# A change to a kernel

A Trainium2 kernel in raw Bass. Each change is traced through the code before it is run; then its result is given, and at the end why.

## The inputs

From the reference program:

~~~python
kernel_name = 'mk_perceiver_d1_seqx_r4_9c0083'
~~~

The reference program's inputs, by name, type and shape:

~~~text
x: float32 [2, 256, 256]
ctx_1024: float32 [2, 4096, 256]
L0_xattn_w_q: float32 [256, 1024]
L0_xattn_w_k: float32 [256, 1024]
L0_xattn_w_v: float32 [256, 1024]
L0_xattn_w_o: float32 [1024, 256]
L0_attn_Wq: float32 [256, 1024]
L0_attn_Wkv: float32 [256, 2048]
L0_attn_Wo: float32 [1024, 256]
L0_attn_pre_proj: float32 [16, 16]
L0_attn_post_proj: float32 [16, 16]
L0_attn_mem_k: float32 [16, 16, 64]
L0_attn_mem_v: float32 [16, 16, 64]
L0_ffn_w_gate: float32 [768, 256]
L0_ffn_w_up: float32 [768, 256]
L0_ffn_w_down: float32 [256, 768]
~~~

## The kernel

This version passes the check below. Parts that the changes do not touch are left out, as marked.

~~~python
from contextlib import ExitStack
import concourse.bass as bass
from concourse import mybir
F32 = mybir.dt.float32
F32R = mybir.dt.float32r
ALU = mybir.AluOpType
ACT = mybir.ActivationFunctionType
X = mybir.AxisListType.X
P = 128
BATCH, SEQ, D = 2, 256, 256
CTX = 4096
HEADS, DH = 16, 64
INNER = HEADS * DH
TOK_TILES = BATCH * SEQ // P
QT = SEQ // P
DC = D // P
PAIRS = HEADS // 2
# ... lines 18 to 26 left out
    def sem(self, name):
        return self.stack.enter_context(self.nc.semaphore(name))
def wait_past(eng, sem, value):
    if not isinstance(value, int) or value > 0:
        eng.wait_ge(sem, value)
NORMALISED = 3 * TOK_TILES
def normalise_rows(dve, x, out, stats, moments, chain, inverse_std):
    n = 0
    for t in range(TOK_TILES):
        dve.bn_stats(stats[:, t, :], x[:, t, :]).then_inc(chain, 1)
    n += TOK_TILES
    dve.wait_ge(chain, n)
    for t in range(TOK_TILES):
        dve.bn_aggr(moments[:, t, :], stats[:, t, :]).then_inc(chain, 1)
    n += TOK_TILES
    dve.wait_ge(inverse_std, 3)
    for t in range(TOK_TILES):
        dve.tensor_scalar(out[:, t, :], x[:, t, :], moments[:, t, 0:1], moments[:, t, 1:2],
                          ALU.subtract, ALU.mult).then_inc(chain, 1)
    assert n + TOK_TILES == NORMALISED
def invert_std(pool, moments, power, chain, inverse_std):
    pool.memset(power[:, :], -0.5).then_inc(inverse_std, 1)
    pool.wait_ge(chain, 2 * TOK_TILES)
# ... lines 50 to 52 left out
def cross_attention(nc, x, ctx_in, w_q, w_k, w_v, w_o, x_res, ident):
    CHUNK = 512
    STEPS = CTX // CHUNK
    KT = CHUNK // P
    LOAD = 4
    LOADS = CTX // P // LOAD
    HALF = CTX // P // 2
# ... lines 60 to 62 left out
    with ExitStack() as stack:
# ... lines 64 to 76 left out
        xn = prob_sum[:, 0, :].rearrange("p (t d) -> p t d", t=TOK_TILES)
        xnT = r.sbuf("xnT", [P, DC, BATCH * SEQ])
        stats = r.sbuf("stats", [P, TOK_TILES, 6])
        moments = r.sbuf("moments", [P, TOK_TILES, 2])
        power = r.sbuf("power", [P, TOK_TILES])
# ... lines 82 to 86 left out
        step_max = r.sbuf("step_max", [P, QT, 2, STEPS])
        row_max = r.sbuf("row_max", [P, QT, 2])
        neg_max = r.sbuf("neg_max", [P, QT, P])
# ... lines 90 to 158 left out
        def pairs_of_batch(eng, b, body):
            body(b * PAIRS, b, 0, 0)
            with eng.Fori(0, PAIRS // 2 - 1) as k:
# ... lines 162 to 167 left out
        def context_high(act, n):
            act.wait_ge(ctxT_made, n + 1)
            for c, bank in enumerate(context_banks(n)):
                act.activation(ctxT_hi[:, c, n % LOADS * CHUNK:(n % LOADS + 1) * CHUNK], bank, ACT.Copy
                               ).then_inc(ctx_high, 1)
        def context_low(dve, n):
            keys = slice(n % LOADS * CHUNK, (n % LOADS + 1) * CHUNK)
            for c, bank in enumerate(context_banks(n)):
                dve.wait_ge(ctx_high, DC * n + c + 1)
                dve.tensor_tensor(ctxT_lo[:, c, keys], bank, ctxT_hi[:, c, keys].bitcast(F32), ALU.subtract
                                  ).then_inc(ctx_low, 1)
        def next_group(b, i, j):
            last_pair = isinstance(i, int) and i == PAIRS - 1 and b < BATCH - 1
# ... lines 181 to 189 left out
        def _(sp):
            def load_weights(i):
                widths = (PAIR, PAIR, PAIR if isinstance(i, int) and i == PAIRS - 1 else 2 * PAIR)
                for n, (w, width) in enumerate(zip((w_q, w_k, w_v), widths)):
                    sp.dma_start(w_raw[:, :, n * PAIR:n * PAIR + width],
                                 w[:, bass.ds(i * PAIR, width)].rearrange("(c p) n -> p c n", p=P)
                                 ).then_inc(w_loaded, 16)
            sp.dma_start(x_res[:, :, :], x_tiles).then_inc(x_loaded, 16)
            for b in range(BATCH):
                for n in range(b * LOADS, (b + 1) * LOADS):
                    slot, before = slot_of(n)
                    if before > 0:
                        sp.wait_ge(ctxT_made, load_before(n) + 1)
                    tiles = slice(n % LOADS * LOAD, (n % LOADS + 1) * LOAD)
                    sp.dma_start(rows_of(n), ctx_tiles[b, :, tiles, :]).then_inc(ctx_loaded[slot], 16)
                    if n == SLOTS - 1:
                        load_weights(0)
                def body(it, b, i, parity):
                    wait_past(sp, w_low, it)
                    wait_past(sp, wq_copied, it)
                    if not is_first(it):
                        load_weights(i)
                    wait_past(sp, y_made, it)
                    sp.dma_start(wo_pair[:, :], w_o[bass.ds(i * P, P), :]).then_inc(wo_loaded, 16)
                pairs_of_batch(sp, b, body)
        @block.gpsimd
        def _(pool):
            pool.memset(ident[:, :], 0.0).then_inc(ident_made, 1)
            pool.wait_ge(ident_made, 1)
            pool.affine_select(out=ident[:, :], in_=ident[:, :], compare_op=ALU.not_equal, fill=1.0, base=0,
# ... lines 220 to 229 left out
            def body(it, b, i, parity):
# ... lines 231 to 234 left out
                for j in range(STEPS):
                    keys = slice(j * CHUNK, (j + 1) * CHUNK)
                    pool.wait_ge(k_staged, STEPS * it + j + 1)
                    pool.wait_ge(k_high, 2 * (STEPS * it + j) + 2)
                    pool.tensor_tensor(k_split[0:DH, B, keys], k_staged_b[j % 2], k_split[DH:P, B, keys].bitcast(F32),
# ... lines 240 to 242 left out
            for b in range(BATCH):
                pairs_of_batch(pool, b, body)
        @block.scalar
        def _(act):
# ... lines 247 to 251 left out
            def copy_v(b, i, parity, j):
                for m, half, for_next in v_pieces(b, i, parity, j):
# ... lines 254 to 258 left out
                    own = v_near[:, tiles, :] if half == parity else v_far[:, half, tiles, :]
                    act.activation(own, src[:, :, 0:PAIR], ACT.Copy).then_inc(v_copied, 1)
            def body(it, b, i, parity):
# ... lines 262 to 264 left out
                for h in (A, B):
                    for half in (0, DH):
                        act.activation(q_twice[half:half + DH, h, :], v_ps[h * DH:(h + 1) * DH, 0:SEQ],
                                       ACT.Copy).then_inc(q_high, 1)
                for j in range(STEPS + 1):
                    if j < STEPS:
                        keys = slice(j * CHUNK, (j + 1) * CHUNK)
                        act.wait_ge(k_made, STEPS * it + j + 1)
                        ps = k_ps[j % 2]
                        act.activation(k_split[0:DH, A, keys], ps[0:DH, :], ACT.Copy).then_inc(k_high, 1)
                        act.activation(k_split[DH:P, B, keys], ps[DH:P, :], ACT.Copy).then_inc(k_high, 1)
# ... lines 276 to 278 left out
                    if j > 0:
                        keys = slice((j - 1) * CHUNK, j * CHUNK)
                        act.wait_ge(k_high, 2 * (STEPS * it + j))
                        act.activation(k_ones[0:DH, A, keys], k_split[0:DH, A, keys].bitcast(F32), ACT.Copy
                                       ).then_inc(k_copied, 1)
                        act.activation(k_ones[DH:P, B, keys], k_split[DH:P, B, keys].bitcast(F32), ACT.Copy
# ... lines 285 to 306 left out
            for b in range(BATCH):
# ... lines 308 to 317 left out
        def _(dve):
# ... lines 319 to 326 left out
            def add_output(before, b):
                dve.wait_ge(y_made, before + 1)
                dst = x_res[:, b * QT:(b + 1) * QT, :]
                dve.tensor_tensor(dst, dst, out_ps[:, :].rearrange("p (t d) -> p t d", t=QT), ALU.add
                                  ).then_inc(y_added, 1)
            def body(it, b, i, parity):
# ... lines 333 to 340 left out
                for j in range(STEPS + 1):
                    if j < STEPS:
                        keys = slice(j * CHUNK, (j + 1) * CHUNK)
# ... lines 344 to 346 left out
                        dve.tensor_tensor(k_split[DH:P, A, keys], ps[0:DH, :], k_split[0:DH, A, keys].bitcast(F32),
# ... lines 348 to 379 left out
                half = KT * SEQ // 2
                dve.tensor_tensor(prob_sum[:, :, 0:half], prob_sum[:, :, 0:half], prob_sum[:, :, half:2 * half],
# ... lines 382 to 387 left out
            for b in range(BATCH):
# ... lines 389 to 395 left out
            divide(BATCH * PAIRS - 1)
            add_output(BATCH * PAIRS - 1, BATCH - 1)
        @block.tensor
        def _(pe):
            mm = pe.matmul
            pe.wait_ge(ident_made, 2)
            def transpose_context(n):
# ... lines 403 to 408 left out
                for t in range(LOAD):
                    for c in range(DC):
                        last = pe.transpose(context_banks(n)[c][:, t * P:(t + 1) * P],
                                            rows_of(n)[:, t, c * P:(c + 1) * P], ident[:, :])
                last.then_inc(ctxT_made, 1)
            def transpose_x():
                pe.wait_ge(norm_chain, NORMALISED)
                for c in range(DC):
                    for t in range(TOK_TILES):
                        last = pe.transpose(k_ps[c][:, t * P:(t + 1) * P], xn[:, t, c * P:(c + 1) * P], ident[:, :])
                    last.then_inc(xT_made, 1)
            def project_q(it, b):
                pe.wait_ge(wq_copied, it + 1)
                for c in range(DC):
                    last = mm(v_ps[:, 0:SEQ], wq_pair[:, c, :], xnT[:, c, b * SEQ:(b + 1) * SEQ],
# ... lines 424 to 427 left out
            def project_k(it, j):
                passes = passes_of()
                for n, (w, s, c) in enumerate(passes):
                    last = mm(k_ps[j % 2][:, :], w[:, c, 0:PAIR], s[:, c, j * CHUNK:(j + 1) * CHUNK],
                              start=(n == 0), stop=(n == len(passes) - 1))
                last.then_inc(k_made, 1)
            def project_v(it, b, i, parity, j, tiles=None):
# ... lines 435 to 439 left out
                for (m, half, for_next), t in todo:
# ... lines 441 to 447 left out
                    tile = half * HALF + j * V_TILES + t
                    for n, (w, s, c) in enumerate(passes):
                        last = mm(v_bank(m)[:, t * 2 * PAIR:t * 2 * PAIR + width], s[:, c, tile * P:(tile + 1) * P],
# ... lines 451 to 453 left out
            def scores_for_max(it, j):
                keys = slice(j * CHUNK, (j + 1) * CHUNK)
                for h in (A, B):
# ... lines 457 to 461 left out
                    for qt in range(QT):
                        last = mm(scores[h][:, qt, :], q_twice[:, h, qt * P:(qt + 1) * P], k_split[:, h, keys],
                                  start=True, stop=True)
                    last.then_inc(pre_made, 1)
            def scores_by_keys(it, j, h):
                if j > 0:
                    pe.wait_ge(exp_done, 2 * (STEPS * it + j - 1) + h + 1)
                for t in range(KT):
                    keys = slice((j * KT + t) * P, (j * KT + t + 1) * P)
                    out = flat_scores[h][:, t * SEQ:(t + 1) * SEQ]
                    mm(out, k_split[:, h, keys], q_twice[:, h, :], start=True, stop=False)
                    last = mm(out, k_ones[:, h, keys], q_low_max[:, h, :], start=False, stop=True)
                last.then_inc(scores_made, 1)
            def product_with_v(it, b, i, parity, j):
# ... lines 476 to 478 left out
                for t in range(KT):
                    half, tile = (j * KT + t) // HALF, (j * KT + t) % HALF
                    v = v_near[:, tile, :] if half == parity else v_far[:, 1 - parity, tile, :]
                    for h in (A, B):
                        last = mm(out_ps[h * DH:(h + 1) * DH, SEQ:2 * SEQ], v[:, h * DH:(h + 1) * DH],
# ... lines 484 to 486 left out
            def sum_over_keys(it):
                pe.wait_ge(fold_done, 2 * it + 2)
                for h in (A, B):
                    last = mm(out_ps[h * DH:(h + 1) * DH, 0:SEQ], ones[:, :], prob_sum[:, h, 0:SEQ],
                              start=True, stop=True)
                last.then_inc(den_made, 1)
            def project_output(it):
                pe.wait_ge(outT_ready, it + 1)
                pe.wait_ge(wo_loaded, 16 * (it + 1))
                for qt in range(QT):
                    last = mm(out_ps[:, qt * D:(qt + 1) * D], outT[:, qt * P:(qt + 1) * P], wo_pair[:, :],
                              start=True, stop=True)
                last.then_inc(y_made, 1)
            def body(it, b, i, parity):
# ... lines 501 to 528 left out
                for qt in range(QT):
                    last = pe.transpose(k_ps[0][:, qt * P:(qt + 1) * P], neg_max[:, qt, :], ident[:, :])
# ... lines 531 to 547 left out
            for b in range(BATCH):
# ... lines 549 to 555 left out
            sum_over_keys(BATCH * PAIRS - 1)
            project_output(BATCH * PAIRS - 1)
MEM = 16
KEYS = MEM + SEQ
ROWS = P // HEADS
GPS = 2
STEP_ROWS = GPS * ROWS
SA_STEPS = SEQ // STEP_ROWS
RING = 3
LOW = -3.0e38
PADDED = MEM + SEQ
SECOND = P // STEP_ROWS - 1
TAIL = KEYS - 2 * P
TAIL_ROWS = 32
# ... lines 570 to 580 left out
def load_ffn_weight(sp, dst, w, loaded):
    sp.dma_start(dst.rearrange("p (t i) -> p t i", t=w.shape[0] // P),
# ... lines 583 to 609 left out
def transpose_weight(pe, w, row_tiles, k, out, ident):
    width = FF * D // P // row_tiles
    c, t = k // row_tiles, k % row_tiles
    return pe.transpose(out, w[:, t * width + c * P:t * width + (c + 1) * P], ident[:, :])
def self_attention(nc, w_q, w_kv, w_o, pre_proj, post_proj, mem_k, mem_v, w_gate, w_up, hidden_wT,
                   x_res, ident):
    with ExitStack() as stack:
        r = Resources(nc, stack)
        LATE = SEQ - SECOND * STEP_ROWS
        shared = r.sbuf("shared", [P, HEADS * (SEQ + LATE)])
        wq_sb = shared[:, 0:DC * INNER].rearrange("p (c n) -> p c n", c=DC)
        wkv_sb = shared[:, DC * INNER:3 * DC * INNER].rearrange("p (c n) -> p c n", c=DC)
        mixed = [shared[:, 0:HEADS * SEQ].rearrange("p (k i) -> p k i", k=HEADS),
                 shared[:, HEADS * SEQ:].rearrange("p (k i) -> p k i", k=HEADS)]
        wide = r.sbuf("wide", [P, HEADS * SEQ])
        hidden_w = [wide[:, n * FF * D // P:(n + 1) * FF * D // P] for n in (GATE, UP)]
        mixed_tail = r.sbuf("mixed_tail", [BATCH * TAIL_ROWS, HEADS, STEP_ROWS])
# ... lines 627 to 629 left out
        xn = normed[:, 0:TOK_TILES * D].rearrange("p (t d) -> p t d", t=TOK_TILES)
        xnT = r.sbuf("xnT2", [P, DC, BATCH * PADDED + TAIL_ROWS - TAIL])
        xnT_tokens = xnT[:, :, 0:BATCH * PADDED].rearrange("p c (b n) -> p c b n", b=BATCH)[:, :, :, MEM:PADDED]
        outT = normed[:, :].rearrange("p (k i) -> p k i", k=PAIRS)
        stats = r.sbuf("stats2", [P, TOK_TILES, 6])
        moments = r.sbuf("moments2", [P, TOK_TILES, 2])
        power = r.sbuf("power2", [P, TOK_TILES])
        q_sb = r.sbuf("q_sb", [P, PAIRS, BATCH * SEQ])
        kT = r.sbuf("kT", [P, PAIRS, BATCH, KEYS])
        v_sb = r.sbuf("v_sb", [P, TOK_TILES, INNER])
        v_tail = r.sbuf("v_tail", [BATCH * TAIL_ROWS, INNER])
        memk_sb = r.sbuf("memk_sb", [P, 2, DH])
        dots_sb = r.sbuf("dots_sb", [P, HEADS, KEYS])
        grouped = r.sbuf("grouped", [P, 2, P // ROWS, KEYS])
        expd = r.sbuf("expd", [P, RING, GPS, KEYS])
        proj_sb = r.sbuf("proj_sb", [HEADS, 2, HEADS])
        spread = r.sbuf("spread", [HEADS, P])
        same_row = r.sbuf("same_row", [P, ROWS])
        rep = r.sbuf("rep", [P, 2, HEADS])
        kron = r.sbuf("kron", [P, 2, HEADS, ROWS])
# ... lines 650 to 652 left out
        weighted = r.sbuf("weighted", [P, ROWS])
# ... lines 654 to 658 left out
        bank = [r.psum(f"bank{n}", [P, 2, 512]) for n in range(4)]
# ... lines 660 to 672 left out
        padded = r.sem("padded")
        memv_in = r.sem("memv_in")
        kron_made = r.sem("kron_made")
        kron_chain = r.sem("kron_chain")
        memk_made = r.sem("memk_made")
        memk_copied = r.sem("memk_copied")
        proj_made = r.sem("proj_made")
# ... lines 680 to 686 stand in the diff
        neg_done = r.sem("neg_done")
        exp_done = r.sem("exp_done2")
        tail_zero = r.sem("tail_zero")
        inv_done = r.sem("inv_done")
        kron_done = r.sem("kron_done")
        post_made = r.sem("post_made")
        mixed_by_act = r.sem("mixed_by_act")
        mixed_by_dve = r.sem("mixed_by_dve")
        out_made = r.sem("out_made")
        out_copied = r.sem("out_copied")
        y_made = r.sem("y_made2")
        y_added = r.sem("y_added2")
        Q, K, V = range(3)
# ... lines 700 to 706 stand in the diff
                return [ring.rearrange("p (g c) -> p g c", g=GPS)[:, :, at:end]]
            return [ring[:, at:end].unsqueeze(1), bank[3][:, 1, at:end].unsqueeze(1)]
        def mix_group(n, g, keys):
            places = mix_places(n, 0, keys)
            return places[0][:, g, :] if len(places) == 1 else places[g][:, 0, :]
# ... lines 712 to 724 stand in the diff
            sp.dma_start(wq_sb, w_q.rearrange("(c p) n -> p c n", p=P)).then_inc(wq_in, 16)
            sp.dma_start(wkv_sb, w_kv.rearrange("(c p) n -> p c n", p=P)).then_inc(wkv_in, 16)
            sp.dma_start(proj_sb[:, 0, :], pre_proj).then_inc(small_in, 16)
            sp.dma_start(proj_sb[:, 1, :], post_proj).then_inc(small_in, 16)
            for pair in range(PAIRS):
                sp.dma_start(memk_sb[pair * MEM:(pair + 1) * MEM, :, :],
                             mem_k[2 * pair:2 * pair + 2].rearrange("h m d -> m h d")).then_inc(small_in, 16)
            for n, w in ((GATE, w_gate), (UP, w_up)):
                load_ffn_weight(sp, hidden_w[n], w, hidden_in)
# ... lines 734 to 747 stand in the diff
                    for m in range(BATCH):
                        sp.dma_start(v_sb[0:MEM, m * QT, :].rearrange("m (h d) -> m h d", h=HEADS),
                                     mem_v.rearrange("h m d -> m h d")).then_inc(memv_in, 16)
        @block.gpsimd
        def _(pool):
            pool.memset(xnT[:, :, :], 0.0).then_inc(padded, 1)
            pool.memset(spread[:, :], 1.0).then_inc(consts, 1)
            for n in range(GPS):
                for c in range(STEP_ROWS):
                    pool.memset(columns[:, n, c:c + 1], float(c - n * ROWS)).then_inc(consts, 1)
            pool.wait_ge(consts, 1 + GPS * STEP_ROWS)
            pool.affine_select(out=spread[:, :], in_=spread[:, :], compare_op=ALU.is_ge, fill=0.0, base=0,
                               pattern=[[1, P]], channel_multiplier=-ROWS).then_inc(consts, 1)
            pool.wait_ge(consts, 2 + GPS * STEP_ROWS)
            pool.affine_select(out=spread[:, :], in_=spread[:, :], compare_op=ALU.is_ge, fill=0.0, base=ROWS - 1,
# ... lines 763 to 773 stand in the diff
            if kind == Q:
                queries = src.rearrange("p (t g r) -> p t g r", g=P // ROWS, r=ROWS)
                ins = copy(q_sb[:, m, :].rearrange("p (t r g) -> p t g r", g=P // ROWS, r=ROWS), queries)
            elif kind == K:
                ins = copy(kT[:, m, :, MEM:KEYS], src.rearrange("p (b n) -> p b n", b=BATCH))
            elif m >= 2 * TOK_TILES:
                ins = copy(v_tail[:, (m % 2) * 512:(m % 2 + 1) * 512], src[0:BATCH * TAIL_ROWS])
            else:
                ins = copy(v_sb[:, m // 2, (m % 2) * 512:(m % 2 + 1) * 512], src)
            ins.then_inc(proj_copied[n % 2], 1)
        def copy_dots(eng, scaled_copy, n):
            t = n // PAIRS % QT
            pair = n % PAIRS
# ... lines 787 to 794 stand in the diff
            return to[:, :, i:i + STEP_ROWS].rearrange("p k (g r) -> p g k r", g=GPS)
        def late_steps(n):
            return n // SA_STEPS * (SA_STEPS - SECOND) + max(0, n % SA_STEPS - SECOND)
        def mixed_source(n, rows, half, at):
            return bank[n % 2][0:rows, half, at:at + GPS * P].rearrange("p (g k r) -> p g k r", g=GPS, k=HEADS)
        @block.scalar
        def _(act):
            def copy(out, src):
                return act.activation(out, src, ACT.Copy)
            def scaled_copy(out, src):
                return act.activation(out, src, ACT.Copy, scale=SCALE)
            def copy_projections(first, end):
                for n in range(first, end, 2):
                    act.wait_ge(proj_made, n + 1)
                    copy_projection(copy, n)
            def exponentials(n):
                keys = step_keys(n % SA_STEPS)
# ... lines 812 to 815 left out
                for g in range(GPS):
                    act.activation(expd[:, n % RING, g, 0:keys], mix_group(n, g, keys), ACT.Exp,
                                   bias=neg_top[:, n % RING, g:g + 1], accum_out=total[:, n % RING, g:g + 1]
                                   ).then_inc(exp_done, 1)
            def copy_mixed(n):
                act.wait_ge(post_made, n + 1)
                copy(mixed_place(n, mixed[0]), mixed_source(n, P, 0, 0)).then_inc(mixed_by_act, 1)
# ... lines 823 to 832 stand in the diff
                     ).then_inc(hidden_copied, 1)
            for b in range(BATCH):
                first = b * SA_STEPS
                for n in range(first, first + SA_STEPS):
# ... lines 837 to 847 stand in the diff
        @block.vector
        def _(dve):
            normalise_rows(dve, x_res, xn, stats, moments, norm_chain, inverse_std)
            dve.wait_ge(padded, 1)
            for c in range(DC):
                dve.wait_ge(xT_made, c + 1)
                dve.tensor_copy(xnT_tokens[:, c], bank[0][:, c, :].rearrange("p (b n) -> p b n", b=BATCH)
                                ).then_inc(xT_copied, 1)
# ... lines 856 to 866 stand in the diff
                dve.tensor_tensor(kron[:, n, :, :], rep[:, n, :].unsqueeze(2).to_broadcast([P, HEADS, ROWS]),
                                  same_row[:, :].unsqueeze(1).to_broadcast([P, HEADS, ROWS]), ALU.mult
                                  ).then_inc(kron_chain, 1)
            dve.wait_ge(consts, 3 + GPS * STEP_ROWS)
            dve.tensor_tensor(weighted[:, :], same_row[:, :], columns[:, 0, 0:ROWS], ALU.mult).then_inc(kron_chain, 1)
            dve.wait_ge(kron_chain, 5)
            dve.tensor_reduce(row_of[:, :], weighted[:, :], X, ALU.add).then_inc(kron_chain, 1)
# ... lines 874 to 878 left out
            def copy_projections(first, end):
                for n in range(first + 1, end, 2):
                    dve.wait_ge(proj_made, n + 1)
                    copy_projection(dve.tensor_copy, n)
                    m, part = n // 2 // W_PARTS, n // 2 % W_PARTS
                    if m > UP:
                        continue
                    if m > 0 and part == 0:
                        dve.wait_ge(hidden_chain, m * W_OPS)
                    quantise_weight(dve, part, hidden_w[m], w_scales, hidden_chain, m * W_OPS)
            def scaled_copy(out, src):
                return dve.tensor_scalar(out, src, SCALE, None, ALU.mult)
            def maximum(n):
                keys = step_keys(n % SA_STEPS)
                dve.wait_ge(mix_made, n + 1)
                lasts, places = mix_places(n, keys - STEP_ROWS, keys), mix_places(n, 0, keys)
# ... lines 895 to 913 left out
            def copy_mixed(n):
                if n % SA_STEPS < SECOND:
                    return
                dve.wait_ge(post_made, n + 1)
                if n % SA_STEPS == SA_STEPS - 1:
                    rows = slice(n // SA_STEPS * TAIL_ROWS, n // SA_STEPS * TAIL_ROWS + TAIL)
                    dve.tensor_copy(mixed_tail[rows, :, :].rearrange("p k (g r) -> p g k r", g=GPS),
                                    mixed_source(n, TAIL, 1, GPS * P))
                ins = dve.tensor_copy(mixed_place(n, mixed[1], SECOND * STEP_ROWS), mixed_source(n, P, 1, 0))
                ins.then_inc(mixed_by_dve, 1)
# ... lines 924 to 933 stand in the diff
                    maximum(n)
                    if n >= first + 1:
# ... lines 936 to 947 stand in the diff
                                      ).then_inc(y_added, 1)
        @block.tensor
        def _(pe):
            mm = pe.matmul
            pe.wait_ge(norm_chain, NORMALISED)
            for c in range(DC):
                for t in range(TOK_TILES):
                    last = pe.transpose(bank[0][:, c, t * P:(t + 1) * P], xn[:, t, c * P:(c + 1) * P], ident[:, :])
                last.then_inc(xT_made, 1)
            pe.wait_ge(xT_copied, DC)
            pe.wait_ge(wq_in, 16)
# ... lines 959 to 967 stand in the diff
                if n == 1:
                    pe.wait_ge(wkv_in, 16)
                if n == 3:
# ... lines 971 to 978 stand in the diff
                    elif kind == K:
                        w, a = wkv_sb[:, c, m * P:(m + 1) * P], xnT_tokens[:, c]
                    else:
                        at = INNER + (m % 2) * 512
                        first = m // 2 // QT * PADDED + m // 2 % QT * P
                        a = wkv_sb[:, c, at:at + 512]
                        if m < 2 * TOK_TILES:
                            w = xnT[:, c, first:first + P]
                        else:
                            w = [xnT[:, c, b * PADDED + QT * P:b * PADDED + QT * P + TAIL_ROWS] for b in range(BATCH)]
                    if kind == V and m >= 2 * TOK_TILES:
                        for b in range(BATCH):
                            last = mm(projection_bank(n)[b * TAIL_ROWS:(b + 1) * TAIL_ROWS], w[b], a,
                                      start=(c == 0), stop=(c == DC - 1))
                    else:
                        last = mm(projection_bank(n), w, a, start=(c == 0), stop=(c == DC - 1))
                last.then_inc(proj_made, 1)
            def dots(n):
                t, b, pair = n // PAIRS % QT, n // PAIRS // QT, n % PAIRS
                keys = dot_keys(t)
                if n >= 2:
                    pe.wait_ge(dots_copied[n % 2], (n - 2) // 2 + 1)
# ... lines 1001 to 1007 stand in the diff
                b, s = n // SA_STEPS, n % SA_STEPS
# ... lines 1009 to 1015 stand in the diff
                    group = s * GPS + g
                    last = mm(mix_group(n, g, keys), kron[:, 0, :, :].rearrange("p k r -> p (k r)"),
                              grouped[:, group // (P // ROWS), group % (P // ROWS), 0:keys], start=True, stop=True)
                last.then_inc(mix_made, 1)
            def post(n):
                b, s = n // SA_STEPS, n % SA_STEPS
                pe.wait_ge(kron_done, GPS * (n + 1))
                pe.wait_ge(tail_zero, b * RING + min(s + 1, RING))
                if n >= 2:
                    pe.wait_ge(mixed_by_act, n - 1)
                    wait_past(pe, mixed_by_dve, late_steps(n - 1))
                for g in range(GPS):
                    e, k = expd[:, n % RING, g, :], kron_scaled[:, n % RING, g, :]
# ... lines 1029 to 1034 stand in the diff
                last.then_inc(post_made, 1)
            def product_with_v(n):
                b, pair = n // PAIRS, n % PAIRS
                if n % PAIRS >= 2 :
                    pe.wait_ge(out_copied, n - 1)
                tail = slice(b * TAIL_ROWS, b * TAIL_ROWS + TAIL)
                heads = [(2 * pair + half, bank[2 + n % 2][half * DH:(half + 1) * DH, 0, :]) for half in range(2)]
                for k, out in heads:
                    mm(out[:, 0:SEQ], v_sb[:, b * QT, k * DH:(k + 1) * DH], mixed[0][:, k, :], start=True, stop=False)
                for k, out in heads:
                    mm(out[:, SECOND * STEP_ROWS:SEQ], v_sb[:, b * QT + 1, k * DH:(k + 1) * DH], mixed[1][:, k, :],
                       start=False, stop=False)
                for k, out in heads:
                    last = mm(out[:, SEQ - STEP_ROWS:SEQ], v_tail[tail, k * DH:(k + 1) * DH], mixed_tail[tail, k, :],
                              start=False, stop=True)
                last.then_inc(out_made, 1)
            def output(n):
                for pair in range(PAIRS):
                    last = mm(bank[2 + n % 2][:, 1, 0:D], outT[:, pair, n % QT * P:(n % QT + 1) * P], wo_sb[:, pair, :],
                              start=(pair == 0), stop=(pair == PAIRS - 1))
                last.then_inc(y_made, 1)
# ... lines 1056 to 1069 stand in the diff
                pe.wait_ge(hidden_chain, (m + 1) * W_OPS)
                for k in range(4 * WT_BANKS):
                    at = m * WT_BANKS + k // 4
                    if k % 4 == 0 and at >= 4:
                        pe.wait_ge(hidden_copied, at - 3)
                    last = transpose_weight(pe, hidden_w[m], FC, k, hidden_bank(at)[:, k % 4 * P:(k % 4 + 1) * P], ident)
                    if k % 4 == 3:
                        last.then_inc(hidden_made, 1)
            pe.wait_ge(hidden_copied, 2 * WT_BANKS)
            pe.wait_ge(wo_in, 16)
            for b in range(BATCH):
                first = b * SA_STEPS
                for eng in range(2):
                    pe.wait_ge(dots_copied[eng], (b + 1) * QT * PAIRS // 2)
                if b > 0:
                    pe.wait_ge(y_added, b * QT)
# ... lines 1086 to 1099 stand in the diff
                for n in range(b * QT, (b + 1) * QT):
                    output(n)
def gated_ffn(nc, w_down, hidden_wT, x_res, out, ident):
    A_MAX = 2.0 ** 15 - 1.0
    U_STEPS = 65536.0
    N = BATCH * SEQ
    TOP, BOTH, SCL, INV = FC, FC + 1, FC + 2, FC + 3
    with ExitStack() as stack:
        r = Resources(nc, stack)
# ... lines 1109 to 1111 left out
        xn = r.sbuf("xn3", [P, TOK_TILES, D])
        xqT = r.sbuf("xqT", [P, DC, N])
        stats = r.sbuf("stats3", [P, TOK_TILES, 6])
        moments = r.sbuf("moments3", [P, TOK_TILES, 2])
        power = r.sbuf("power3", [P, TOK_TILES])
# ... lines 1117 to 1122 left out
        bank = [r.psum(f"ffn_bank{n}", [P, 512]) for n in range(8)]
# ... lines 1124 to 1150 left out
        CHUNKS = [TOK_TILES * D // 512, FC, FC, FC, FC]
        BEFORE = [sum(CHUNKS[:n]) for n in range(6)]
        PIECES = [1, 3, 0, 3, TOK_TILES]
# ... lines 1154 to 1164 left out
        def round_pass(eng, which, m, t):
# ... lines 1166 to 1169 left out
            return eng.tensor_scalar(t, t, one, two, op_one, op_two)
        def pieces(which):
            if which == INPUT:
                return [xn[:, :, :].rearrange("p t d -> p (t d)")]
            if which == PRODUCT:
                return [sig[:, :, t * P:(t + 1) * P] for t in range(TOK_TILES)]
            tensor = {GATES: gate, UPS: up, GATED: sig}[which]
            return [tensor[:, piece, :] for piece in thirds]
        def hidden_bank(n):
            return bank[n % 6]
        block = stack.enter_context(nc.Block())
        @block.sync
        def _(sp):
            load_ffn_weight(sp, w_down_sb[:, :], w_down, w_in)
            for t in range(TOK_TILES):
                sp.wait_ge(y_added, t + 1)
                sp.dma_start(out.rearrange("b (t p) d -> p (b t) d", p=P)[:, t, :], x_res[:, t, :]).then_inc(stored, 16)
            sp.wait_ge(stored, 16 * TOK_TILES)
# ... lines 1188 to 1201 left out
        def _(act):
# ... lines 1203 to 1211 left out
            for which, place in ((GATES, gate), (UPS, up)):
                for c in range(FC):
# ... lines 1214 to 1221 left out
                    if which == UPS and c % 2 == 1:
                        n = c // 2
                        act.wait_ge(wT_made, n + 1)
                        act.activation(downT[:, 2 * n:2 * n + 2, :].rearrange("p c d -> p (c d)"),
                                       bank[6 + n % 2][:, :], ACT.Copy).then_inc(wT_copied, 1)
# ... lines 1227 to 1240 left out
        def _(dve):
# ... lines 1242 to 1277 left out
            for c in range(DC):
                dve.wait_ge(xqT_made, c + 1)
                dve.tensor_copy(xqT[:, c, :], bank[6 + c][:, :]).then_inc(xqT_copied, 1)
# ... lines 1281 to 1319 left out
            for t in range(TOK_TILES):
                dve.wait_ge(y_made, t + 1)
                dve.tensor_tensor(x_res[:, t, :], x_res[:, t, :], bank[t][:, 0:D], ALU.add).then_inc(y_added, 1)
        @block.tensor
        def _(pe):
            mm = pe.matmul
            pe.wait_ge(q_chain, ROUNDED[INPUT])
            for c in range(DC):
                for t in range(TOK_TILES):
                    last = pe.transpose(bank[6 + c][:, t * P:(t + 1) * P], xn[:, t, c * P:(c + 1) * P], ident[:, :])
                last.then_inc(xqT_made, 1)
            pe.wait_ge(xqT_copied, DC)
            for n in range(2 * FC):
# ... lines 1333 to 1336 left out
                for c in range(DC):
                    last = mm(hidden_bank(n)[:, :], w[:, c, n % FC * P:(n % FC + 1) * P], xqT[:, c, :],
                              start=(c == 0), stop=(c == DC - 1))
                last.then_inc(hidden_made, 1)
                if n >= FC and n % 2 == 1:
# ... lines 1342 to 1345 left out
                    for k in range(4):
                        last = transpose_weight(pe, w_down_sb[:, :], DC, at * 4 + k,
                                                bank[6 + at % 2][:, k * P:(k + 1) * P], ident)
# ... lines 1349 to 1352 left out
            for t in range(TOK_TILES):
                pe.wait_ge(q_chain, pass_count(PRODUCT, 2, t))
                for c in range(FC):
                    last = mm(bank[t][:, 0:D], sig[:, c, t * P:(t + 1) * P], downT[:, c, :],
                              start=(c == 0), stop=(c == FC - 1))
                last.then_inc(y_made, 1)
def perceiver_layer(nc, x, ctx_1024, x_w_q, x_w_k, x_w_v, x_w_o, a_w_q, a_w_kv, a_w_o, pre_proj, post_proj,
                    mem_k, mem_v, w_gate, w_up, w_down, out):
    with ExitStack() as stack:
        r = Resources(nc, stack)
        ident = r.sbuf("ident", [P, P])
        x_res = r.sbuf("x_res", [P, TOK_TILES, D])
        cross_attention(nc, x, ctx_1024, x_w_q, x_w_k, x_w_v, x_w_o, x_res, ident)
        hidden_wT = r.sbuf("hidden_wT", [P, 2, FF * D // P])
        self_attention(nc, a_w_q, a_w_kv, a_w_o, pre_proj, post_proj, mem_k, mem_v, w_gate, w_up, hidden_wT,
                       x_res, ident)
        gated_ffn(nc, w_down, hidden_wT, x_res, out, ident)
# ... lines 1370 to 1391 left out
~~~

## The check

Each version is built for the chip and then run in the instruction-level simulator with its race detector on. The run must end, and the outputs must be finite and agree with the reference within bounds. A version can fail by a data race, a semaphore race, a deadlock, NaN or inf, wrong values, a read of memory that it has not written, or a refusal by the build. The simulator fills memory that was never written with NaN and refuses most reads of bytes that still belong to an earlier tile. The race detector takes semaphore waits and drains, with what follows from them, as order. Queue order serves between TensorE's matmuls and transposes, except in the row-tile case below; on another engine it does not order a compute instruction's write after an earlier compute instruction's read, whatever the distance. It also counts as data races, when nothing orders them, two engines on one PSUM bank and 32-partition quadrant, reads included; two matmuls from different row tiles of one tiling mode into one bank and quadrant; and two Pool instructions in which different Q7 cores both read or both write the same 16 partitions, the cores being counted from each operand's start partition. A wait on an engine's compute instruction covers its earlier compute instructions. Most reads of SBUF or PSUM bytes last written under another tensor's name are refused, padding included.

## Change 1, to the kernel above

~~~diff
--- before.py
+++ after.py
@@ -680,7 +680,7 @@
         proj_copied = [r.sem("proj_by_act"), r.sem("proj_by_dve")]
         dots_made = r.sem("dots_made")
         dots_copied = [r.sem("dots_by_act"), r.sem("dots_by_dve")]
-        regrouped = [r.sem(f"regrouped{pair}") for pair in range(PAIRS)]
+        regrouped = [[r.sem(f"regrouped_{eng}{pair}") for pair in range(PAIRS)] for eng in ("sp", "pool")]
         mix_made = r.sem("mix_made")
         masked = r.sem("masked")
         top_done = r.sem("top_done")
@@ -700,7 +700,6 @@
         projections = [(kind, n) for n in range(PAIRS) for kind in (Q, K)] + [(V, n) for n in range(2 * TOK_TILES + 2)]
         NPROJ = len(projections)
         NQK = 2 * PAIRS
-        V_BOUNDS = [NQK, NQK + TOK_TILES, NPROJ]
         def mix_places(n, at, end):
             ring = [bank[2][:, 0, :], bank[2][:, 1, :], bank[3][:, 0, :]][n % RING]
             if end <= 512 // GPS:
@@ -712,13 +711,24 @@
         def places_until(n):
             return n + n // SA_STEPS
         def projection_bank(n):
-            return bank[n % 4 if n < NQK else 2 + n % 2][:, 0, :]
+            return bank[2 + n % 4 // 2][:, n % 2, :]
         def hidden_bank(n):
             return bank[2 + n // 2 % 2][:, n % 2, :]
         def dot_keys(t):
             return MEM + (t + 1) * P
         def step_keys(s):
             return MEM + (s + 1) * STEP_ROWS
+        def regroup(eng, b, t, half):
+            if b > 0:
+                eng.wait_ge(mix_made, (b - 1) * SA_STEPS + (t + 1) * SA_STEPS // QT)
+            for h in range(half, HEADS, 2):
+                n = (b * QT + t) * PAIRS + h // 2
+                eng.wait_ge(dots_copied[n % 2], n // 2 + 1)
+                keys = dot_keys(t)
+                eng.dma_start(grouped[h * ROWS:(h + 1) * ROWS, t, :, 0:keys], dots_sb[:, h, 0:keys]
+                              ).then_inc(regrouped[h % 2][h // 2], 16)
+        def dots_at(n):
+            return 2 * P if n // PAIRS == QT else 0
         block = stack.enter_context(nc.Block())
         @block.sync
         def _(sp):
@@ -734,14 +744,7 @@
             sp.dma_start(wo_sb[:, :, :], w_o.rearrange("(c p) n -> p c n", p=P)).then_inc(wo_in, 16)
             for b in range(BATCH):
                 for t in range(QT):
-                    if b > 0:
-                        sp.wait_ge(mix_made, (b - 1) * SA_STEPS + (t + 1) * SA_STEPS // QT)
-                    for h in range(HEADS):
-                        n = (b * QT + t) * PAIRS + h // 2
-                        sp.wait_ge(dots_copied[n % 2], n // 2 + 1)
-                        keys = dot_keys(t)
-                        sp.dma_start(grouped[h * ROWS:(h + 1) * ROWS, t, :, 0:keys],
-                                     dots_sb[:, h, 0:keys]).then_inc(regrouped[h // 2], 16)
+                    regroup(sp, b, t, 0)
                 if b == 0:
                     for eng in range(2):
                         sp.wait_ge(proj_copied[eng], NPROJ // 2)
@@ -763,11 +766,20 @@
                                pattern=[[-1, P]], channel_multiplier=ROWS).then_inc(consts, 1)
             invert_std(pool, moments, power, norm_chain, inverse_std)
             for b in range(BATCH):
+                if b > 0:
+                    for t in range(QT):
+                        regroup(pool, b, t, 1)
                 for s in range(RING):
                     n = b * SA_STEPS + s
                     if n >= RING:
                         pool.wait_ge(post_made, n - RING + 1)
                     pool.memset(expd[:, n % RING, :, step_keys(s):KEYS], 0.0).then_inc(tail_zero, 1)
+                if b == 0:
+                    for t in range(QT):
+                        regroup(pool, b, t, 1)
+        def dots_inside(n):
+            k = 2 * (n - SA_STEPS // QT)
+            return [QT * PAIRS + k, QT * PAIRS + k + 1] if 0 <= k < PAIRS else []
         def copy_projection(copy, n):
             kind, m = projections[n]
             src = projection_bank(n)
@@ -787,8 +799,9 @@
             keys = dot_keys(t)
             eng.wait_ge(dots_made, n + 1)
             if n >= PAIRS:
-                eng.wait_ge(regrouped[pair], 32 * (n // PAIRS))
-            scaled_copy(dots_sb[:, 2 * pair:2 * pair + 2, 0:keys], bank[n % 2][:, :, 0:keys]
+                for half in range(2):
+                    eng.wait_ge(regrouped[half][pair], 16 * (n // PAIRS))
+            scaled_copy(dots_sb[:, 2 * pair:2 * pair + 2, 0:keys], bank[n % 2][:, :, dots_at(n):dots_at(n) + keys]
                         ).then_inc(dots_copied[n % 2], 1)
         def mixed_place(n, to, skipped=0):
             i = n % SA_STEPS * STEP_ROWS - skipped
@@ -823,10 +836,17 @@
             def copy_scores(b, t):
                 for n in range((b * QT + t) * PAIRS, (b * QT + t + 1) * PAIRS, 2):
                     copy_dots(act, scaled_copy, n)
-            copy_projections(0, NQK)
-            for t in range(QT):
-                copy_scores(0, t)
-                copy_projections(V_BOUNDS[t], V_BOUNDS[t + 1])
+            for m in range(PAIRS):
+                copy_projections(2 * m, 2 * m + 2)
+                if m > 0 and (m - 1) % 2 == 0:
+                    copy_dots(act, scaled_copy, m - 1)
+            if (PAIRS - 1) % 2 == 0:
+                copy_dots(act, scaled_copy, PAIRS - 1)
+            for n in range(PAIRS, 2 * PAIRS):
+                if n % 2 == 0:
+                    copy_dots(act, scaled_copy, n)
+                    copy_projections(NQK + n - PAIRS - 0, NQK + n - PAIRS + 2 - 0)
+            copy_projections(NQK + PAIRS, NPROJ)
             for n in range(2 * WT_BANKS):
                 act.wait_ge(hidden_made, n + 1)
                 copy(hidden_wT[:, n // WT_BANKS, n % WT_BANKS * 512:(n % WT_BANKS + 1) * 512], hidden_bank(n)
@@ -837,11 +857,13 @@
                     exponentials(n)
                     if n >= first + 2:
                         copy_mixed(n - 2)
+                    for m in dots_inside(n):
+                        if m % 2 == 0:
+                            copy_dots(act, scaled_copy, m)
                 copy_mixed(first + SA_STEPS - 2)
                 copy_mixed(first + SA_STEPS - 1)
                 if b < BATCH - 1:
-                    for t in range(QT):
-                        copy_scores(b + 1, t)
+                    copy_scores(b + 1, 1)
                 for n in range(b * PAIRS, (b + 1) * PAIRS):
                     act.wait_ge(out_made, n + 1)
                     copy(outT[:, n % PAIRS, :], bank[2 + n % 2][:, 0, 0:SEQ]).then_inc(out_copied, 1)
@@ -856,11 +878,11 @@
             dve.tensor_reduce(same_row[:, :], ident[:, :].rearrange("p (h r) -> p r h", r=ROWS), X, ALU.add
                               ).then_inc(kron_chain, 1)
             dve.wait_ge(kron_made, 1)
-            dve.tensor_copy(rep[:, :, :].rearrange("p a k -> p (a k)"), bank[3][:, 0, 0:2 * HEADS]
+            dve.tensor_copy(rep[:, :, :].rearrange("p a k -> p (a k)"), bank[1][:, 0, 0:2 * HEADS]
                             ).then_inc(kron_chain, 1)
             dve.wait_ge(memk_made, 1)
             for b in range(BATCH):
-                dve.tensor_copy(kT[:, :, b, 0:MEM], bank[3][:, 1, 0:P].rearrange("p (k m) -> p k m", m=MEM)
+                dve.tensor_copy(kT[:, :, b, 0:MEM], bank[1][:, 1, 0:P].rearrange("p (k m) -> p k m", m=MEM)
                                 ).then_inc(memk_copied, 1)
             dve.wait_ge(kron_chain, 2)
             for n in range(2):
@@ -924,10 +946,17 @@
             def copy_scores(b, t):
                 for n in range((b * QT + t) * PAIRS + 1, (b * QT + t + 1) * PAIRS, 2):
                     copy_dots(dve, scaled_copy, n)
-            copy_projections(0, NQK)
-            for t in range(QT):
-                copy_scores(0, t)
-                copy_projections(V_BOUNDS[t], V_BOUNDS[t + 1])
+            for m in range(PAIRS):
+                copy_projections(2 * m, 2 * m + 2)
+                if m > 0 and (m - 1) % 2 == 1:
+                    copy_dots(dve, scaled_copy, m - 1)
+            if (PAIRS - 1) % 2 == 1:
+                copy_dots(dve, scaled_copy, PAIRS - 1)
+            for n in range(PAIRS, 2 * PAIRS):
+                if n % 2 == 1:
+                    copy_dots(dve, scaled_copy, n)
+                    copy_projections(NQK + n - PAIRS - 1, NQK + n - PAIRS + 2 - 1)
+            copy_projections(NQK + PAIRS, NPROJ)
             for b in range(BATCH):
                 first = b * SA_STEPS
                 for n in range(first, first + SA_STEPS):
@@ -936,12 +965,14 @@
                         invert(n - 1)
                     if n >= first + 2:
                         copy_mixed(n - 2)
+                    for m in dots_inside(n):
+                        if m % 2 == 1:
+                            copy_dots(dve, scaled_copy, m)
                 invert(first + SA_STEPS - 1)
                 copy_mixed(first + SA_STEPS - 2)
                 copy_mixed(first + SA_STEPS - 1)
                 if b < BATCH - 1:
-                    for t in range(QT):
-                        copy_scores(b + 1, t)
+                    copy_scores(b + 1, 1)
                 for n in range(b * QT, (b + 1) * QT):
                     dve.wait_ge(y_made, n + 1)
                     dve.tensor_tensor(x_res[:, n, :], x_res[:, n, :], bank[2 + n % 2][:, 1, 0:D], ALU.add
@@ -959,9 +990,9 @@
             def small_constants():
                 pe.wait_ge(small_in, 16 * (2 + PAIRS))
                 pe.wait_ge(consts, 3 + GPS * STEP_ROWS)
-                mm(bank[3][:, 0, 0:2 * HEADS], spread[:, :], proj_sb[:, :, :].rearrange("p a k -> p (a k)"),
+                mm(bank[1][:, 0, 0:2 * HEADS], spread[:, :], proj_sb[:, :, :].rearrange("p a k -> p (a k)"),
                    start=True, stop=True).then_inc(kron_made, 1)
-                pe.transpose(bank[3][:, 1, 0:P], memk_sb[:, :, :].rearrange("p a d -> p (a d)"), ident[:, :]
+                pe.transpose(bank[1][:, 1, 0:P], memk_sb[:, :, :].rearrange("p a d -> p (a d)"), ident[:, :]
                              ).then_inc(memk_made, 1)
             def project(n):
                 kind, m = projections[n]
@@ -971,8 +1002,7 @@
                     small_constants()
                     pe.wait_ge(memk_copied, BATCH)
                 if n >= 4:
-                    back = 4 if n < NQK else 2
-                    pe.wait_ge(proj_copied[n % 2], (n - back) // 2 + 1)
+                    pe.wait_ge(proj_copied[n % 2], (n - 4) // 2 + 1)
                 for c in range(DC):
                     if kind == Q:
                         w, a = wq_sb[:, c, m * P:(m + 1) * P], xnT_tokens[:, c]
@@ -1001,7 +1031,7 @@
                 for half in range(2):
                     tokens = (b * QT + t) * P
                     rows = slice(half * DH, (half + 1) * DH)
-                    last = mm(bank[n % 2][:, half, 0:keys], q_sb[rows, pair, tokens:tokens + P],
+                    last = mm(bank[n % 2][:, half, dots_at(n):dots_at(n) + keys], q_sb[rows, pair, tokens:tokens + P],
                               kT[rows, pair, b, 0:keys], start=True, stop=True)
                 last.then_inc(dots_made, 1)
             def mix(n):
@@ -1009,7 +1039,8 @@
                 keys = step_keys(s)
                 if s % (SA_STEPS // QT) == 0:
                     for pair in range(PAIRS):
-                        pe.wait_ge(regrouped[pair], 32 * (b * QT + s // (SA_STEPS // QT) + 1))
+                        for half in range(2):
+                            pe.wait_ge(regrouped[half][pair], 16 * (b * QT + s // (SA_STEPS // QT) + 1))
                 if n >= RING:
                     pe.wait_ge(exp_done, GPS * (n - RING + 1))
                 for g in range(GPS):
@@ -1029,6 +1060,8 @@
                     last = mm(bank[n % 2][:, 0, g * P:(g + 1) * P], e[:, 0:P], k, start=True, stop=True)
                     if s >= SECOND:
                         last = mm(bank[n % 2][:, 1, g * P:(g + 1) * P], e[:, P:2 * P], k, start=True, stop=True)
+                    if s == SA_STEPS - 1 and g == 0 and b < BATCH - 1:
+                        pe.wait_ge(dots_copied[n % 2], 3 * PAIRS // 2)
                     if s == SA_STEPS - 1:
                         last = mm(bank[n % 2][0:TAIL, 1, (GPS + g) * P:(GPS + g + 1) * P], e[:, 2 * P:KEYS], k,
                                   start=True, stop=True)
@@ -1056,14 +1089,21 @@
             def all_dots(b, t):
                 for n in range((b * QT + t) * PAIRS, (b * QT + t + 1) * PAIRS):
                     dots(n)
-            for n in range(NQK):
+            def dots_of_pair(m):
+                for eng in range(2):
+                    pe.wait_ge(proj_copied[eng], m + 1)
+                dots(m)
+            for m in range(PAIRS):
+                project(2 * m)
+                project(2 * m + 1)
+                if m > 0:
+                    dots_of_pair(m - 1)
+            dots_of_pair(PAIRS - 1)
+            for n in range(PAIRS):
+                dots(PAIRS + n)
+                project(NQK + n)
+            for n in range(NQK + PAIRS, NPROJ):
                 project(n)
-            for eng in range(2):
-                pe.wait_ge(proj_copied[eng], NQK // 2)
-            for t in range(QT):
-                all_dots(0, t)
-                for n in range(V_BOUNDS[t], V_BOUNDS[t + 1]):
-                    project(n)
             for eng in range(2):
                 pe.wait_ge(proj_copied[eng], NPROJ // 2)
             for m in (GATE, UP):
@@ -1086,14 +1126,15 @@
                 for n in range(first, first + SA_STEPS + RING - 1):
                     if n < first + SA_STEPS:
                         mix(n)
+                        for m in dots_inside(n):
+                            dots(m)
                     if n >= first + RING - 1:
                         post(n - RING + 1)
                 pe.wait_ge(mixed_by_act, first + SA_STEPS)
                 pe.wait_ge(mixed_by_dve, late_steps(first + SA_STEPS))
                 pe.wait_ge(memv_in, 16 * BATCH)
                 if b < BATCH - 1:
-                    for t in range(QT):
-                        all_dots(b + 1, t)
+                    all_dots(b + 1, 1)
                 for n in range(b * PAIRS, (b + 1) * PAIRS):
                     product_with_v(n)
                 pe.wait_ge(out_copied, (b + 1) * PAIRS)
~~~

### Trace

**Step 1. The hunks.**
- Semaphores: `regrouped` becomes `[half][pair]`, for SP and Pool.
- `V_BOUNDS` goes. `projection_bank(n)` cycles through four PSUM banks of `bank[2]` and `bank[3]`.
- `regroup` is new, and `dots_at` puts dots 16..23 at column 256.
- SP regroups even heads and Pool odd heads, around the `expd` memsets.
- `dots_inside(n)` is new, and `copy_dots` waits on two semaphores and reads at `dots_at(n)`.
- ACT: projection copies are interleaved with dots copies, and dots 16..23 are copied inside the batch 0 loop.
- DVE: the same, and the small constants are read from `bank[1]`.
- PE: the small constants go to `bank[1]`, `project` waits four back, and `mix` waits on both semaphores.
- PE: `post` gains a wait at s = 15, and the dots and projections are reordered.
- PE: `dots(m)` is called after `mix(n)`, and only `all_dots(b + 1, 1)` remains later.

**Step 2. Numbers.** SA_STEPS = 16, QT = 2, PAIRS = 8, NQK = 16, NPROJ = 26, SECOND = 7, GPS = 2. `dot_keys` is 144 or 272. `dots_inside`: n = 8 gives [16, 17], 9 gives [18, 19], 10 gives [20, 21], 11 gives [22, 23], and other n give []. Columns 256:400 fit the 512 of one bank.

**Step 3. Are the small constants in `bank[1]` safe?** `small_constants()` runs at n = 3, followed by `pe.wait_ge(memk_copied, BATCH)`. DVE's two `memk_copied` copies follow its `rep` copy. The first later write to `bank[1]` is `dots(1)`, after project(5). That wait closes it. `bank[0]` had its transposed x read before `pe.wait_ge(xT_copied, DC)`, so `dots(0)` is clear too. DVE waits for `kron_made` before copying projection 1. PE needs no copy until project(4), so no cycle forms there.

**Step 4. Do projections reuse a bank too early?** Banks are n = 0: `bank[2]` half 0, 1: half 1, 2 and 3: `bank[3]`, 4: `bank[2]` half 0. Project(4) waits `proj_copied[0] >= 1`, the copy of 0. Project(25) waits `proj_copied[1] >= (21)//2+1 = 11`, the copy of 21. Each reuse is covered.

**Step 5. Do the copy sequences match?** ACT copies projections 0, 2, dots 0, 4, and so on. DVE copies 1, 3, 5, dots 1, and so on. For V, ACT at n = 8 has `copy_projections(16, 18)`, giving 16. DVE at n = 9 has (16, 18), giving 17. At n = 14 and 15 the range is (22, 24), then (24, 26) follows. Every one of 0..25 is copied once. `dots_of_pair(m)` waits m+1 on each engine, which covers projections 2m and 2m+1. This holds.

**Step 6. Regrouping.** Head h uses `regrouped[h % 2][h // 2]`, one 16 per (b, t) for each semaphore. `copy_dots(8)` waits 16 on both and `copy_dots(16)` waits 32. Each next DMA on a semaphore waits for a later `dots_copied`, whose copy waited for the previous 16, so two increments are never in flight together. Pool's batch 0 memsets need no `post_made`, so they do not block its regroup. In batch 1 Pool waits for dots 24..31, which PE issues before any batch 1 `mix`. No cycle appears.

**Step 7. PE in the batch 0 loop.** Trips: n = 6 is mix(6), post(4). n = 7 is mix(7), post(5). n = 8 is mix(8), dots(16), dots(17), post(6). `post(4)` wrote `bank[0]` half 0 columns 0:256, and `post(5)` wrote `bank[1]` half 0. `dots(16)` writes `bank[0][:, half, 256:400]` for both halves, all 128 rows. The columns are disjoint from those of `post`, but half 0 is the same 2 KiB PSUM bank. The Trainium skill's PSUM page states that two engines in one bank and quadrant collide even at disjoint columns, a TensorE write against a ScalarE read included. The question is whether ACT's read of `post(4)` is finished before `dots(16)`.

**Step 8. What PE knows at `dots(16)`.**
- `dots(16)` waits `dots_copied[0] >= (16-2)//2+1 = 8`: dots 0..14, copied before the loop.
- `mix(8)` waits `exp_done >= GPS*(8-3+1) = 12`: exponentials(5).
- `mix(8)` also waits `regrouped` at 32, all from before the loop or from the early regroup of t = 1.
- `post(5)` waited `mixed_by_act >= 4`: copy_mixed(0..3).
- `post(5)` waited `kron_done >= 12`, work for step 5, which needs at most the exponentials of step 5.
- `post(5)` waited `mixed_by_dve` at `late_steps(4) = 0`, so nothing.

ACT's order is exponentials(5), copy_mixed(3), exponentials(6), copy_mixed(4). The latest ACT instruction known is copy_mixed(3). `copy_mixed(4)` reads `bank[0]` half 0, and its wait `post_made >= 5` only puts it after post(4). The old order got this from `post(6)`, with `pe.wait_ge(mixed_by_act, n - 1)` = 5, but that wait now stands after `dots(16)` in the trip.

**Step 9. Can another path close it?** The `exponentials` lines left out are ACT waits, which can only delay `copy_mixed(4)`, not tell PE that it finished. The PE waits in `mix` and `dots` are all printed. Maximum(6) on DVE gates exponentials(6), and nothing that PE waits on depends on it being copied out. So the ACT read of `bank[0]` half 0 and the PE write of `dots(16)` are unordered. `dots(17)` has it worse: copy_mixed(5) on `bank[1]` is one step later still.

**Step 10. The other direction.** `copy_dots(22)` on ACT reads `bank[0]` after exponentials(11) and copy_mixed(9). `post(10)`, at n = 12, writes `bank[0]` half 0. It waits `mixed_by_act >= 9` (copy_mixed(8)) and step 10's `kron_done`; mix(12) waits for exponentials(9). None covers `copy_dots(22)`, so this is a second unordered pair. By contrast `copy_dots(20)` is covered, since `dots(22)` waits `dots_copied[0] >= 11`.

**Step 11. The added wait in `post(15)`.** `dots_copied[1] >= 12` covers dots up to 23, and those copies stand at trips 8..11. It orders the overlapping bytes of columns 256:512 in half 1, and it blocks nothing. It concerns bytes at s = 15, not the banks shared at trips 8 to 12.

**Step 12. Does anything hang first?** dots(18) waits for `copy_dots(16)`, which follows copy_mixed(6), which needs post(6) at trip 8, before dots(18). The chain moves forward. Values would be sound if no collision occurred, because the columns are disjoint and every matmul involved is a single `start=True, stop=True`.

**Step 13. Weighing.** The first fault is the write of `dots(16)` against ACT's `copy_mixed(4)` in one PSUM bank and the same quadrants, with no wait between them. `dots(17)` against copy_mixed(5) and `post(10)` against `copy_dots(22)` follow. The forecast is a data race by bank conflict.

Verdict before the run: it fails with a data race (chance of passing: 4 in 100).

### Result

The version failed with a data race.

~~~text
PsumBankConflict: PSUM bank conflict (core 0): PE WRITE(bank0) and the earlier Activation READ(bank0) both use PSUM bank 0, partitions 0-31, and nothing orders them: the earlier instruction is Activation instruction #1343 and engine PE is only synchronized with Activation instructions through #1340.
Prior Instruction I-8697 : ACT Activation wait:S[post_made]>=5 out=[dt.float32@shared_set+64:[[6400, 128], [8, 2], [256, 16], [1, 8]]] in=[dt.float32@bank0_set:[[1024, 128], [1, 256]], 0, 1, 0] func=ActivationFunctionType.Copy  update:S[mixed_by_act]++1
Current Instruction I-9834 :  PE Matmult wait:S[dots_by_act]>=8 out=[dt.float32@bank0_set+256:[[1024, 128], [1, 144]]] in=[dt.float32@kT_set+272:[[4352, 64], [1, 144]], dt.float32@q_sb_set+256:[[4096, 64], [1, 128]]] start_tensor_calc=True stop_tensor_calc=True tile_size=(64, 128) tile_position=(0, 0) 
~~~

## Trying a fix

Step 8 found it: `post_made>=5` marks copy_mixed(4), #1343, `dots_by_act>=8` marks dots(16), and #1340 fits copy_mixed(3). Step 10 holds too. Both directions need waits. With dots before post(6), awaiting `copy_dots(16)` would deadlock behind copy_mixed(6), so dots must move after post.

~~~diff
--- before.py
+++ after.py
@@ -1127,8 +1127,12 @@
                     if n < first + SA_STEPS:
                         mix(n)
-                        for m in dots_inside(n):
-                            dots(m)
                     if n >= first + RING - 1:
+                        for m in dots_inside(n - 1):
+                            pe.wait_ge(dots_copied[m % 2], m // 2 + 1)
                         post(n - RING + 1)
+                    for m in dots_inside(n):
+                        pe.wait_ge(mixed_by_act, n - 1)
+                        wait_past(pe, mixed_by_dve, late_steps(n - 1))
+                        dots(m)
                 pe.wait_ge(mixed_by_act, first + SA_STEPS)
                 pe.wait_ge(mixed_by_dve, late_steps(first + SA_STEPS))
~~~

Before each inner dots, PE now knows copy_mixed(n - 2) finished on both engines; before post(7) to post(10) it knows the previous trip's dots are copied, which also covers post(11). The awaited copies stand behind posts already issued, so no cycle appears: copy_dots(16) follows copy_mixed(6), whose post(6) precedes dots(16). DVE counts run 0, 1, 2, 3. A hidden fault in the new Pool regrouping or the left-out lines remains the main risk. Chance of passing: 87 in 100.

The patched version passed the check.

The pass confirms the forecast: no conflict and no deadlock, the new Pool regrouping included. It was not run on a chip. The patch cures the fault and keeps the inner dots, but places them after `post`. It orders a little more than each bank needs: `dots(17)` needs `mixed_by_act` at 6 and waits for 7. "dots must move after post" is too strong: putting `copy_dots` before `copy_mixed` on ACT and DVE is another way to avoid that deadlock.

## Why change 1 failed

The deciding rule is that two engines may not use one PSUM bank and quadrant unordered. The check gives it. Before the change, batch 1's dots stood after `pe.wait_ge(mixed_by_act, first + SA_STEPS)` and the `mixed_by_dve` wait. Starting at column 256 changes the bytes, not the bank. A chip would be exposed too: when the accesses coincide, the Trainium skill's PSUM page reports status 1004 and mostly wrong data for the reader.

The trace in hindsight. The forecast of the trace was right, and steps 7 and 8 decided it.

Step 3 is false in "PE needs no copy until project(4)": `dots_of_pair(0)` stands before project(4) and waits for `proj_copied` at 1 on both engines. Its conclusion holds, because the small constants are issued before that wait, so no cycle forms.

Step 10's pair, `copy_dots(22)` and `post(10)`, is real by the printed code, though no run showed it and the lines of `invert` are left out. The patched version closes it with the wait before `post`. Step 10 calls `copy_dots(20)` covered, which is true against `post(10)`.

The trace looked at no pair of reads. In the failing version `post(7)` follows `dots(19)`, so DVE's `copy_dots(19)` and ACT's `copy_mixed(7)` could both read half 0 of `bank[1]` with nothing printed between them. ACT's `copy_dots(20)` and DVE's `copy_mixed(8)` stand alike on half 1 of `bank[0]`. With dots after `post`, PE waits for one read before it issues the work that the other read needs.

Step 9 rested on left-out ACT and DVE lines. The message settles its doubt: no hidden path orders `copy_mixed(4)`.

To carry over. When matmuls are moved into a pipelined loop on PSUM banks already in use, recount at the new call site which reads PE has waited for, by bank and quadrant. Then check the last read before the new write, the new read against the next old write, and the new read against the other engine's reads; disjoint columns do not help.
